# A change to a kernel

A Trainium2 kernel in raw Bass. Each change is traced through the code before it is run; then its result is given, and at the end why.

## The inputs

From the reference program:

~~~python
kernel_name = 'mk_gnn_preln_d2_gnn_r8_443d4d'
~~~

The reference program's inputs, by name, type and shape:

~~~text
x: float32 [6250, 256]
src: int32 [106250]
dst: int32 [106250]
edge_attr_4: float32 [106250, 4]
edge_attr_8: float32 [106250, 8]
node_vec1: float32 [6250, 1]
L0_gnn_sc_w0: float32 [64, 64]
L0_gnn_sc_w1: float32 [64, 64]
L0_gnn_lin1_w0: float32 [64, 64]
L0_gnn_lin1_w1: float32 [64, 64]
L0_gnn_fc_w1: float32 [8, 64]
L0_gnn_fc_w2: float32 [64, 256]
L0_gnn_lin2_w00: float32 [64, 64]
L0_gnn_lin2_w01: float32 [64, 64]
L0_gnn_lin2_w10: float32 [64, 64]
L0_gnn_lin2_w11: float32 [64, 64]
L1_gnn_W1: float32 [256, 256]
L1_gnn_att_src1: float32 [4, 64]
L1_gnn_att_dst1: float32 [4, 64]
L1_gnn_b1: float32 [256]
L1_gnn_W2: float32 [256, 256]
L1_gnn_att_src2: float32 [4, 64]
L1_gnn_att_dst2: float32 [4, 64]
L1_gnn_b2: float32 [256]
~~~

## The kernel

This version passes the check below. Parts that the changes do not touch are left out, as marked.

~~~python
import math
from contextlib import ExitStack
import concourse.bass as bass
from concourse import mybir
F32 = mybir.dt.float32
I32 = mybir.dt.int32
BF16 = mybir.dt.bfloat16
ALU = mybir.AluOpType
ACT = mybir.ActivationFunctionType
AX = mybir.AxisListType
P = 128
NODES, EDGES, FEAT = 6250, 106250, 256
MUL, HEADS, HID = 64, 4, 64
BLOCKS = -(-NODES // P)
TILES = -(-EDGES // P)
PAIRS = -(-TILES // 2)
STEPS = PAIRS + BLOCKS - 1
SLOTS = 2 * STEPS
CHUNKS = -(-TILES // P)
ROWS = CHUNKS * P
SLOT_CHUNKS = -(-SLOTS // P)
SLOT_COLS = SLOT_CHUNKS * P
GROUP = 16
GROUPS = SLOTS // GROUP
HEAD = HID + 1
SUMS = HEADS * HEAD
ROW = SUMS + HEADS
RING = 8
SCORED = 32
SCORED_GROUPS = SLOTS // SCORED
STEPS_IN = SCORED // 2
HALF = SCORED // 2
SELS = 4
# ... lines 34 to 48 left out
def run_all(n, unroll, body):
    for k in range(n):
        body(k, k % unroll)
def run_ahead(eng, n, ahead, body, unroll=2):
# ... lines 53 to 58 left out
def peeled(k, unroll):
    return isinstance(k, int) and k < unroll
# ... lines 61 to 75 left out
class Chain:
    def __init__(self, eng, sem, per=0):
        self.eng, self.sem, self.per, self.base, self.n = eng, sem, per, 0, 0
    def begin(self, k):
        self.base, self.n = k * self.per, 0
    def __call__(self, ins):
        self.n += 1
        ins.then_inc(self.sem, 1)
        self.eng.wait_ge(self.sem, self.base + self.n)
def build(nc, a, out):
    ctx = ExitStack()
    with ctx:
# ... lines 88 to 90 left out
        def sem(name):
            names[name] = names.get(name, 0) + 1
            held = s.phase.enter_context(nc.semaphore(f"{name}_{names[name]}"))
            s.phase_sems.append(held)
            return held
        def dram(name, shape, dt=F32):
            return nc.dram_tensor(name, shape, dt, kind="Internal").ap()
# ... lines 98 to 101 left out
        def swdge(name, n, counts):
            if name not in s.sent:
                s.sent[name] = [[ctx.enter_context(nc.semaphore(f"{name}{i}")), 0] for i in range(n)]
            before = [(x[0], x[1]) for x in s.sent[name]]
            for x, c in zip(s.sent[name], counts):
                x[1] += c
            return before
        s.swdge = swdge
        s.passed = ctx.enter_context(nc.semaphore("waits_passed"))
        s.sb, s.sem, s.dram = sb, sem, dram
        s.y_rows = dram("y_rows", (BLOCKS * P, FEAT))
        s.res_rows = dram("res_rows", (BLOCKS * P, FEAT))
        s.h_rows = [dram(f"h_rows{n}", (BLOCKS * P, ROW)) for n in (1, 2)]
        s.seg_rows = dram("seg_rows", (SLOT_COLS, 4 * P))
        s.line_rows = dram("line_rows", (SLOT_COLS // SCORED, 6 * SCORED))
# ... lines 117 to 122 stand in the diff
        s.acol = sb("acol", [P, BLOCKS])
        s.src_x = sb("src_x", [P, SLOT_COLS], I32)
        s.dst_x = sb("dst_x", [P, SLOT_COLS])
        s.last_x = sb("last_x", [P, SLOT_COLS])
        s.blk = sb("blk", [1, SLOT_COLS], I32)
        s.idx8 = sb("idx8", [P, GROUPS], I32)
# ... lines 129 to 132 left out
        s.idx = sb("idx", [P, 2, SCORED], I32)
        s.bias = sb("bias", [P, FEAT])
        s.z = sb("z", [P, BLOCKS * (FEAT + ROW)])
# ... lines 136 to 138 left out
        s.arena = sb("arena", [P, 2 * SCORED * ROW])
        s.big_ring = s.arena[:, :].rearrange("p (r f) -> p r f", f=ROW)
        s.work = s.arena[:, 0:4096]
        s.ring = s.arena[:, 4096:4096 + RING * FEAT].rearrange("p (r f) -> p r f", f=FEAT)
# ... lines 143 to 146 left out
        s.edge_x = s.arena[:, 9472:9472 + 4 * SLOT_COLS].rearrange("p (c s) -> p c s", c=4)
        s.i8 = sb("i8", [P, 4], I32)
        s.w8 = sb("w8", [P, 8 * P])
        s.ps = ctx.enter_context(nc.psum_tensor("ps", [P, 8, 512], F32))
        phase(nc, s, prepare, a)
        phase(nc, s, conv_edges, a)
# ... lines 153 to 161 stand in the diff
        s.phase_sems = []
        program(nc, s, *args)
        with nc.Block() as block:
            @block.gpsimd
            def _(pool):
                for used in s.phase_sems:
                    pool.sem_clear(used)
def prepare(nc, s, a):
    made, put, st_blk, got_blk, line_st, got_next = (s.sem(n) for n in
        ("made", "put", "st_blk", "got_blk", "line_st", "got_next"))
    last_in, iotas, pl, dv = (s.sem(n) for n in ("last_in", "iotas", "pool_step", "dve_step"))
    (g_sd, _), = s.swdge("got_ints", 1, [0])
    (g_e4, _), = s.swdge("got_floats", 1, [0])
    mm_q, q_ok, slot_idx, blk_ok, oddb_ok = (s.sem(n) for n in ("mm_q", "q_ok", "slot_idx", "blk_ok", "oddb_ok"))
    tr, pe_tr, ev, lo_ok, seg_ok, cols_ok, k0_t, k0_sb, next_t = (s.sem(n) for n in
        ("tr", "pe_tr", "ev", "lo_ok", "seg_ok", "cols_ok", "k0_t", "k0_sb", "next_t"))
    last_ok, last_t, rep_ok = (s.sem(n) for n in ("last_ok", "last_t", "rep_ok"))
    wt, wz, hc_ok, t_ok, t_sb, mm_ok, mm_used, y_ok = (s.sem(n) for n in
        ("weights", "weights_zero", "hc_ok", "t_ok", "t_sb", "mm_ok", "mm_used", "y_ok"))
    stored = [s.sem("y_stored") for _ in range(2)]
    res_stored, var_ok, sd_ok, stats_ok, nv, ds_ = (s.sem(n) for n in ("res_stored", "var_ok", "sd_ok", "stats_ok", "norm_step", "scale_step"))
    x_ok = [s.sem("x_ok") for _ in range(7)]
    FIRST = 14
    rooms = {"sums": [s.z, BLOCKS * FEAT, BLOCKS * (FEAT + ROW)], "mid": [s.arena, 6950, 9472],
             "tail": [s.arena, 9472 + 4 * SLOT_COLS, 2 * SCORED * ROW], "low": [s.arena, 1792, 6144]}
    def part(n, room="sums", dt=F32, shape=None):
        held = rooms[room]
        v = held[0][:, held[1]:held[1] + n]
        held[1] += n
        assert held[1] <= held[2]
        if dt is not F32:
            v = v.bitcast(dt)
        return v.rearrange(shape[0], **shape[1]) if shape else v
# ... lines 195 to 207 left out
    keep, d1, until, last = (part(SLOT_COLS, "sums", F32, by_e) for _ in range(4))
    seg_flat = part(4 * SLOT_COLS)
# ... lines 210 to 213 left out
    def small(n, dt=F32):
        v = sm[:, m[0]:m[0] + n]
        m[0] += n
        return v if dt is F32 else v.bitcast(dt)
    io_f, io_p, j_i, jg_i = small(P, I32), small(1, I32), small(SLOT_CHUNKS, I32), small(GROUPS, I32)
    pi, pf = small(8, I32), small(8)
# ... lines 220 to 226 stand in the diff
    hT = wk[:, 512:1024].rearrange("p (u h n) -> p u h n", u=2, h=2)
    ysb = wk[:, 1024:1536].rearrange("p (u f) -> p u f", u=2)
    ain, aself = wk[:, 1536:1536 + BLOCKS], wk[:, 1600:1600 + BLOCKS]
    w = s.wk[:, 0:512].rearrange("p (h f) -> p h f", h=2)
# ... lines 231 to 236 left out
    with nc.Block() as block:
        @block.sync
        def _(sp):
# ... lines 240 to 242 left out
            def rows(n):
# ... lines 244 to 247 left out
            for h in range(2):
                for n, (half, name) in enumerate(((lo, "lin1_w1" if h else "lin1_w0"), (hi, "lin1_w1"),
                                                  (lo, "sc_w1" if h else "sc_w0"), (hi, "sc_w1"))):
                    sp.dma_start(w[half, h, n * MUL:(n + 1) * MUL], a[name]).then_inc(wt, 16)
            for n in range(2, 7):
                rows(n)
# ... lines 254 to 256 left out
                sp.dma_start(s.y_rows[k * P:(k + 1) * P, :], ysb[:, u, :]).then_inc(stored[u], 16)
                sp.wait_ge(mm_used, k + 1)
                sp.dma_start(s.res_rows[k * P:(k + 1) * P, :], row_of(k)).then_inc(res_stored, 16)
            def blocks():
# ... lines 261 to 266 stand in the diff
                sp.wait_ge(lo_ok, 1)
                sp.dma_start(s.lo_rows.rearrange("(c p) e -> p c e", p=P), lo_b.rearrange("p (c e) -> p c e", e=P)).then_inc(put, 16)
                sp.wait_ge(seg_ok, 1)
                for n in range(4):
                    sp.dma_start(s.seg_rows[:, n * P:(n + 1) * P].rearrange("(c p) e -> p c e", p=P), seg[:, n, :, :]).then_inc(put, 16)
            def neighbours():
                sp.wait_ge(k0_sb, 1)
                sp.dma_start(s.keep_line[0:SLOT_COLS, :].rearrange("(c p) o -> c (p o)", p=P), rows2[0:SLOT_CHUNKS, 0:P]).then_inc(line_st, 16)
                sp.dma_start(s.keep_line[SLOT_COLS:SLOT_COLS + P, :].rearrange("n o -> o n"), d1[0:1, 0, :]).then_inc(line_st, 16)
                sp.wait_ge(line_st, 32)
                sp.dma_start(nextk[0:SLOT_CHUNKS, :], s.keep_line[1:SLOT_COLS + 1, :].rearrange("(c p) o -> c (p o)", p=P)).then_inc(got_next, 16)
            def lines():
                sp.wait_ge(rep_ok, 1)
                by_kind = s.line_rows.rearrange("(c g) (t x) -> t c g x", g=P // SCORED, t=6)
                for n in range(6):
                    sp.dma_start(by_kind[n], base6[0:SLOT_CHUNKS, n, :].rearrange("c (g s) -> c g s", s=SCORED)).then_inc(put, 16)
# ... lines 283 to 285 left out
                    if k == at:
                        piece()
            sp.wait_ge(res_stored, 16 * BLOCKS)
            for u in range(2):
# ... lines 290 to 296 stand in the diff
            pool.iota(io_f, [[1, P]], base=0, channel_multiplier=0).then_inc(iotas, 1)
            pool.iota(io_p, [[1, 1]], base=0, channel_multiplier=1).then_inc(iotas, 1)
            pool.iota(j_i, [[64, SLOT_CHUNKS]], base=0, channel_multiplier=0).then_inc(iotas, 1)
            pool.iota(jg_i, [[8, GROUPS]], base=0, channel_multiplier=0).then_inc(iotas, 1)
# ... lines 301 to 304 left out
            for dst, src, got in ((sd, a["sd_rows"], g_sd), (prev, a["prev_rows"], g_sd), (e4, a["ea4_rows"], g_e4)):
                for c in range(SLOT_CHUNKS):
                    pool.indirect_dma_start(out=dst[:, c, :], out_offset=None, in_=src,
                                            in_offset=bass.IndirectOffsetOnAxis(ap=t_slot[:, c:c + 1], axis=0)).then_inc(got, 16)
        @block.vector
        def _(dve):
# ... lines 311 to 315 left out
            def slots():
# ... lines 317 to 328 left out
                half, odd, p16, p8odd, p_and7 = (pf[:, n:n + 1] for n in range(5))
                v.tensor_copy(oddb, odd.broadcast_to([P, P])).then_inc(oddb_ok, 1)
                v.tensor_scalar(thr, s.iota[:, 0:48], 1.0, float(P), ALU.add, ALU.mult)
                v.tensor_scalar(jf, j_i, half, None, ALU.add)
                step(v.tensor_scalar(jg, jg_i, p16, None, ALU.add))
                dve.wait_ge(last_in, 16)
                step(v.tensor_copy(lastd, last_i))
                c3 = cmp[:, 0:48 * CHUNKS].rearrange("p (b c) -> p b c", c=CHUNKS)
# ... lines 337 to 348 stand in the diff
                v.tensor_scalar(t_slot, tf, float(ROWS - 1), None, ALU.min).then_inc(slot_idx, 1)
                v.tensor_copy(bi, bf).then_inc(blk_ok, 1)
                step(v.tensor_scalar(negb, bf, -float(P), None, ALU.mult))
                blocks_of(GROUPS, jg, bg)
                step(v.tensor_tensor(tg, jg, bg, ALU.subtract))
# ... lines 354 to 357 left out
            def segments():
                dve.wait_ge(g_sd, 16 * 2 * SLOT_CHUNKS)
# ... lines 360 to 362 left out
                dve.wait_ge(tr, SLOT_CHUNKS)
# ... lines 364 to 374 left out
                v.tensor_copy(cols2[:, SLOT_CHUNKS:2 * SLOT_CHUNKS], npre[:, :, P - 1]).then_inc(cols_ok, 1)
# ... lines 376 to 382 left out
            def ends():
                dve.wait_ge(k0_t, 1)
                v.tensor_copy(rows2[q8, :], s.ps[q8, 4, 0:2 * P]).then_inc(k0_sb, 1)
            def lines():
# ... lines 387 to 399 left out
                v.memset(by_s(D)[:, :, SCORED - 1:SCORED], -BIG).then_inc(rep_ok, 1)
            def ended():
                dve.wait_ge(next_t, 1)
                v.tensor_scalar(last[:, :, P - 1], s.ps[:, 5, 0:SLOT_CHUNKS], -1.0, 1.0, ALU.mult, ALU.add).then_inc(last_ok, 1)
# ... lines 404 to 438 left out
            for k in range(FIRST):
                done = stats(k)
# ... lines 441 to 443 left out
            more = FIRST
            for k in range(BLOCKS):
# ... lines 446 to 448 left out
                for _ in range(4):
                    if more < BLOCKS:
                        done = stats(more)
# ... lines 452 to 458 left out
        def _(pe):
            t = nc.tensor
            transpose, multiply = pe_tile(pe)
            def slots():
                pe.wait_ge(tr, SLOT_CHUNKS)
                pe.wait_ge(g_e4, 16 * SLOT_CHUNKS)
                for c in range(SLOT_CHUNKS):
# ... lines 466 to 469 left out
                    for q4 in range(4):
                        done = t.transpose(s.ps[:, 4 + c % 2, q4 * P:(q4 + 1) * P], e4[:, c, q4 * P:(q4 + 1) * P], s.ident[:, :])
                    done.then_inc(pe_tr, 1)
                pe.wait_ge(cols_ok, 1)
                pe.wait_ge(ev, SLOT_CHUNKS)
                for n in range(2):
                    done = t.transpose(s.ps[0:SLOT_CHUNKS, 4, n * P:(n + 1) * P], cols2[:, n * SLOT_CHUNKS:(n + 1) * SLOT_CHUNKS], s.ident[:, :])
                done.then_inc(k0_t, 1)
            def neighbours():
                pe.wait_ge(got_next, 16)
                t.transpose(s.ps[:, 5, 0:SLOT_CHUNKS], nextk[0:SLOT_CHUNKS, :], s.ident[0:SLOT_CHUNKS, 0:SLOT_CHUNKS]).then_inc(next_t, 1)
            def ended():
                pe.wait_ge(last_ok, 1)
                for c in range(SLOT_CHUNKS):
                    done = t.transpose(s.ps[:, 6 + c // 4, c % 4 * P:c % 4 * P + P], last[:, c, :], s.ident[:, :])
                done.then_inc(last_t, 1)
# ... lines 486 to 499 left out
        def _(act):
# ... lines 501 to 503 left out
            def slots():
                for c in range(SLOT_CHUNKS):
# ... lines 506 to 508 left out
                    nc.scalar.activation(s.edge_x[:, :, c * P:(c + 1) * P],
                                         s.ps[:, 4 + c % 2, :].rearrange("p (q e) -> p q e", e=P), ACT.Copy).then_inc(ev, 1)
# ... lines 511 to 524 left out
def norm_stats(nc, s, x=None):
    dv, var_ok, sd_ok, x_ok = (s.sem(n) for n in ("dve_step", "var_ok", "sd_ok", "x_ok"))
# ... lines 527 to 584 left out
def pool_wait(pool, s, sem, value):
    pool.wait_ge(sem, value)
    if not isinstance(value, int):
        pool.sem_inc(s.passed)
def conv_edges(nc, s, a):
    wt, wz, idx_ok, pre_ok, h_ok, w_ok, msg_ok, sel_ok, agg_ok, zero_ok, z_ok = (s.sem(n) for n in
        ("weights", "weights_zero", "idx_ok", "pre_ok", "h_ok", "w_ok", "msg_ok", "sel_ok", "agg_ok", "zero_ok", "z_ok"))
    x_ok, v_ok = s.sem("x_ok"), s.sem("v_ok")
    got = s.swdge("ring", RING, [SLOTS // RING * 16] * RING)
# ... lines 594 to 598 left out
    sel = s.arena[:, 7936:8960].rearrange("p (b k n) -> p b k n", b=4, k=2)
    h2 = s.arena[:, 8960:9472].rearrange("p (q a e) -> p q a e", q=2, a=2)
    tail = s.arena[:, 9472 + 4 * SLOT_COLS:2 * SCORED * ROW]
    ring = tail[:, 0:RING * FEAT].rearrange("p (r f) -> p r f", f=FEAT)
# ... lines 603 to 605 left out
    w8 = s.w8[:, :].rearrange("p (q m) -> p q m", q=8)
    ps = s.ps
# ... lines 608 to 611 left out
    with nc.Block() as block:
# ... lines 613 to 628 left out
        def _(pool):
            for g in range(GROUPS):
                u = g % 4
                pool.wait_ge(idx_ok, g + 1)
                for n in range(GROUP):
# ... lines 634 to 637 left out
                    pool.indirect_dma_start(out=ring[:, r, :], out_offset=None, in_=s.y_rows,
                                            in_offset=bass.IndirectOffsetOnAxis(ap=rows_of[:, u, n:n + 1], axis=0)).then_inc(got[r][0], 16)
        @block.scalar
        def _(act):
            def stage(g):
                u = g % 4
                if g >= 4:
                    act.wait_ge(got[RING - 1][0], ((g - 3) * GROUP // RING) * 16 + got[RING - 1][1])
                nc.scalar.activation(rows_of[:, u, :], s.src_x[:, bass.ds(g * GROUP, GROUP)], ACT.Copy).then_inc(idx_ok, 1)
# ... lines 647 to 652 left out
            def scaled(pair):
                if pair >= 3:
                    act.wait_ge(msg_ok, pair - 2)
                for k in range(2):
                    slot = 2 * pair + k
                    arrived, before = got[slot % RING]
# ... lines 659 to 716 left out
        def _(dve):
# ... lines 718 to 728 left out
            def messages(pair):
# ... lines 730 to 733 left out
                if pair >= 4:
                    dve.wait_ge(agg_ok, pair - 3)
# ... lines 736 to 743 left out
                v.tensor_tensor(both(m), w[:, :, 0:128].rearrange("p k (c f) -> p k c f", c=2), both(x[:, :, 0:512]), ALU.mult).then_inc(msg_ok, 1)
            def add(pair):
                block = dve.value_load(s.blk[0:1, bass.ds(pair * 2, 1)], min_val=0, max_val=BLOCKS - 1)
                dve.wait_ge(agg_ok, pair + 1)
# ... lines 748 to 763 left out
def conv_out(nc, s, a):
    wt, wz, ld_ok, t_ok, t_sb, mm_ok, x_ok, dv, w_ok = (s.sem(n) for n in
        ("weights", "weights_zero", "res_loaded", "t_ok", "t_sb", "mm_ok", "x_ok", "dve_step", "w_ok"))
    loaded = [s.sem("res_loaded") for _ in range(2)]
# ... lines 768 to 771 left out
    zc, kept = s.sem("z_copied"), s.sem("kept")
# ... lines 773 to 775 left out
    with nc.Block() as block:
        @block.sync
        def _(sp):
# ... lines 779 to 781 left out
            def tile(k, u):
                if not peeled(k, 2):
                    sp.wait_ge(x_ok, k - 1)
                sp.dma_start(res[:, u, :], s.res_rows[bass.ds(k * P, P), :]).then_inc(loaded[u], 16)
                if not peeled(k, 2):
                    keep(k - 2)
            def keep(k):
                sp.dma_start(s.res_rows[bass.ds(k * P, P), :], s.xr[:, bass.ds(k, 1), :].rearrange("p o f -> p (o f)")).then_inc(kept, 16)
# ... lines 790 to 813 left out
        def _(act):
            def tile(k, u):
                if not peeled(k, 2):
                    act.wait_ge(t_ok, k - 1)
                nc.scalar.activation(zb[:, u, :], s.z[:, bass.ds(k * 512, 512)], ACT.Copy).then_inc(zc, 1)
# ... lines 819 to 843 left out
def gat_nodes(nc, s, a):
    names = "wt prep_t prep_sb prep_mm prep_ok in_ok t_ok t_sb mm_ok mm_used dve_step one_ok att_z"
    q = {n: s.sem(n) for n in names.split()}
    stored = [s.sem("h_stored") for _ in range(2)]
# ... lines 848 to 855 left out
    with nc.Block() as block:
        @block.sync
        def _(sp):
            w.load(sp)
            def store(k, u):
                sp.wait_ge(q["mm_used"], k + 1)
                sp.dma_start(s.h_rows[0][bass.ds(k * P, P), :], hrow[:, u, :]).then_inc(stored[u], 16)
# ... lines 863 to 878 left out
        def _(dve):
# ... lines 880 to 883 left out
            def evacuate(k, u):
# ... lines 885 to 891 left out
                v.tensor_copy(s.asd[:, bass.ds(k, 1), :].rearrange("p o h -> p (o h)"), ps[:, FEAT:FEAT + 8]).then_inc(q["mm_used"], 1)
            run_ahead(dve, BLOCKS, lambda k, u: copy_t(dve, k, u), evacuate)
class attention_weights:
# ... lines 895 to 900 left out
    def load(self, sp):
        q, a, nc = self.q, self.a, self.nc
        sp.dma_start(self.all[:, :, 0:FEAT], a["W" + self.name].rearrange("(h p) f -> p h f", p=P)).then_inc(q["wt"], 16)
# ... lines 904 to 922 left out
    def place(self, dve):
        q, s, v = self.q, self.s, self.nc.vector
        v.memset(self.att_flat, 0.0).then_inc(q["att_z"], 1)
        dve.wait_ge(q["prep_t"], 1)
# ... lines 927 to 942 stand in the diff
        v = s.aux[:, o[0]:o[0] + n]
        o[0] += n
        return v if dt is F32 else v.bitcast(dt)
    sel = part(SELS * 2 * P).rearrange("p (b k n) -> p b k n", b=SELS, k=2)
    away = part(2 * 2 * P).rearrange("p (b k n) -> p b k n", b=2, k=2)
    hot = part(HALF * P, BF16).rearrange("p (u e) -> p u e", u=2)
    lo_bc = part(HALF * P, BF16).rearrange("p (u e) -> p u e", u=2)
# ... lines 950 to 957 stand in the diff
    runs = part(2 * P).rearrange("p (t n) -> p t n", t=2)
    run_f, run_b = runs[:, 0, :], runs[:, 1, :]
    ex = part(2 * P).rearrange("p (u n) -> p u n", u=2)
    factor = part(HEADS)
    lin = part(2 * 6 * SCORED).rearrange("p (u t n) -> p u t n", u=2, t=6)
    ends, lines, linesT = (part(2 * SCORED).rearrange("p (t n) -> p t n", t=2) for _ in range(3))
# ... lines 964 to 970 stand in the diff
    bank = [0, 1, 6, 7]
    looked = ps[:, 2, 0:256].rearrange("p (q s) -> p q s", s=SCORED)
    scT, scale_ps, max_ps, row_ps = ps[:, 3, 0:P], ps[:, 4, 0:HEADS], ps[:, 5, 0:P], ps[0:1, 5, P:2 * P]
    ADDS = STEPS_IN + 1
    CHAINED = 13
    last_group = SCORED_GROUPS - 1
# ... lines 977 to 992 stand in the diff
                    if not (isinstance(g, int) and g == 0):
                        sp.wait_ge(hot_ok, (g - 1) * 2 + i + 1)
                    sp.dma_start(lo_bc[:, i, :], lo_lines[bass.ds(g * 2 + i, 1), :].broadcast_to([P, HALF * P])).then_inc(lo_in[i], 16)
                if not peeled(g, 2):
                    sp.wait_ge(max_ok, g - 1)
                for h in range(HEADS):
                    sp.dma_start(seg[h * SCORED:(h + 1) * SCORED, u, :, :].rearrange("p t e -> p (t e)"),
                                 s.seg_rows[bass.ds(g * SCORED, SCORED), :]).then_inc(seg_in[u], 16)
                if not peeled(g, 2):
                    sp.wait_ge(f1_ok, g - 1)
                sp.dma_start(lin[:, u, :, :].rearrange("p t n -> p (t n)"), s.line_rows[bass.ds(g, 1), :].broadcast_to([P, 6 * SCORED])).then_inc(lin_in[u], 16)
# ... lines 1004 to 1022 stand in the diff
                    act.wait_ge(msg_ok, (g - 1) * STEPS_IN)
                nc.scalar.activation(ex[:, u, :], diff, ACT.Exp).then_inc(ex_ok, 1)
            def falls(g, u):
                act.wait_ge(fall_ok, g + 1)
                nc.scalar.activation(fe, fall, ACT.Exp).then_inc(f_ok, 1)
            def distance(g, q):
                pair = g * STEPS_IN + q
                if not (isinstance(g, int) and g == 0 and q < 2):
                    act.wait_ge(sel_ok, pair - 1)
                for k in range(2):
                    last = nc.scalar.activation(away[:, q % 2, k, :], s.iota[:, :], ACT.Abs, scale=-1.0, bias=s.dst_x[:, bass.ds(pair * 2 + k, 1)])
                last.then_inc(abs_ok, 1)
            def select(g, q):
                pair = g * STEPS_IN + q
# ... lines 1037 to 1073 stand in the diff
            t = nc.tensor
            pe.wait_ge(parts_ok, 1)
            def look_up(g, u, q):
                pair = g * STEPS_IN + q
                i = q // (HALF // 2)
                block = pe.value_load(s.blk[0:1, bass.ds(pair * 2, 1)], min_val=0, max_val=BLOCKS - 1)
                pe.wait_ge(hot_ok, g * 2 + i + 1)
                if q == 0 and not (isinstance(g, int) and g == 0):
                    pe.wait_ge(own_ok, g)
# ... lines 1083 to 1088 left out
                last.then_inc(look_ok, 1)
            def source(g):
                pe.wait_ge(asc_ok, g + 1)
                if not (isinstance(g, int) and g == 0):
                    pe.wait_ge(scan_ok, g)
                t.transpose(scT, x3[:, 1, :], s.ident[:, :]).then_inc(tr_ok, 1)
            def maxima(g):
                pe.wait_ge(max_ok, g + 1)
                if not (isinstance(g, int) and g == 0):
                    pe.wait_ge(fall_ok, g)
                t.transpose(max_ps, seg_max, s.ident[:, :])
                t.transpose(row_ps, linesT[:, 0, 0:1], s.ident[:, :]).then_inc(maxT_ok, 1)
            def scale(g):
                pe.wait_ge(f1_ok, g + 1)
                pe.wait_ge(sel_ok, g * STEPS_IN + 1)
                t.matmul(scale_ps, sel[0:1, 0, 0, :], f1, start=True, stop=True).then_inc(scale_ok, 1)
            def collect(g, u, q):
                pair = g * STEPS_IN + q
                pe.wait_ge(msg_ok, pair + 1)
                pe.wait_ge(sel_ok, pair + 1)
# ... lines 1109 to 1115 stand in the diff
                for q in range(STEPS_IN):
                    if not final and q == 8:
                        source(g + 1)
                    if not final and q == 11:
                        maxima(g + 1)
                    collect(g, u, q)
                    if not final:
                        if 0 <= q - 1 < STEPS_IN // 2:
                            look_up(g + 1, 1 - u, 2 * (q - 1))
                            look_up(g + 1, 1 - u, 2 * (q - 1) + 1)
            for q in range(STEPS_IN):
# ... lines 1127 to 1132 left out
        def _(dve):
# ... lines 1134 to 1136 left out
            def one_hot(g, i):
                dve.wait_ge(lo_in[i], g * 16 + 16)
                if not (isinstance(g, int) and g == 0):
                    dve.wait_ge(look_ok, (g - 1) * STEPS_IN + (i + 1) * (STEPS_IN // 2))
                v.tensor_scalar(hot[:, i, :], lo_bc[:, i, :], s.p_f[:, :], None, ALU.is_equal).then_inc(hot_ok, 1)
            def scans(g, u):
                chain.begin(g)
                dve.wait_ge(seg_in[u], (g - u) * 32 + 64)
                dve.wait_ge(tr_ok, g + 1)
                v.tensor_tensor_scan(run_f[:, ::-1], seg[:, u, 0, :], scT, -BIG, ALU.add, ALU.max).then_inc(scan_ok, 1)
                dve.wait_ge(scan_ok, g + 1)
                chain(v.tensor_tensor_scan(run_b[:, ::-1], seg[:, u, 1, ::-1], run_f, -BIG, ALU.add, ALU.max))
            def carry(g, u):
# ... lines 1150 to 1161 left out
                if not (isinstance(g, int) and g == 0):
                    dve.wait_ge(maxT_ok, g)
                chain(v.transpose(linesT, lines))
            def maxima(g, u):
                chain(v.scalar_tensor_tensor(seg_m, seg[:, u, 2, :], linesT[:, 0, 0:1], run_b, ALU.add, ALU.max))
                v.scalar_tensor_tensor(seg_max, seg[:, u, 3, :], linesT[:, 1, 0:1], seg_m, ALU.add, ALU.max).then_inc(max_ok, 1)
            def edges(g, u):
                dve.wait_ge(maxT_ok, g + 1)
                dve.wait_ge(own_ok, g + 1)
                dve.wait_ge(asc_ok, g + 1)
                chain(v.tensor_tensor(x3[:, 0, :], max_ps, x3[:, 2, :], ALU.max))
                chain(v.tensor_tensor(w3, x3, ad.unsqueeze(1).broadcast_to([P, 3, P]), ALU.add))
                flat = w3.rearrange("p t n -> p (t n)")
                chain(v.scalar_tensor_tensor(flat, flat, 0.2, flat, ALU.mult, ALU.max))
                if not (isinstance(g, int) and g == 0):
                    dve.wait_ge(ex_ok, g)
                v.tensor_tensor(diff, w3[:, 1, :], w3[:, 0, :], ALU.subtract).then_inc(diff_ok, 1)
# ... lines 1179 to 1185 stand in the diff
                assert chain.n == CHAINED
            def fallen(g, u):
                dve.wait_ge(f_ok, g + 1)
                v.scalar_tensor_tensor(f1, fe, -1.0, lin[0:1, u, 5, 0:1].broadcast_to([1, HEADS]), ALU.add, ALU.mult).then_inc(f1_ok, 1)
            def rescale(g):
                block = dve.value_load(s.blk[0:1, bass.ds(g * SCORED, 1)], min_val=0, max_val=BLOCKS - 1)
                dve.wait_ge(scale_ok, g + 1)
                v.tensor_scalar(factor, scale_ps, 1.0, None, ALU.add).then_inc(factor_ok, 1)
                dve.wait_ge(factor_ok, g + 1)
                if not (isinstance(g, int) and g == 0):
                    dve.wait_ge(z_ok, g * ADDS)
                dst = s.sums[:, bass.ds(block * ROW, SUMS)].rearrange("p (h f) -> p h f", h=HEADS)
                v.tensor_tensor(dst, dst, factor.unsqueeze(2).broadcast_to([P, HEADS, HEAD]), ALU.mult).then_inc(z_ok, 1)
# ... lines 1199 to 1209 stand in the diff
                dve.wait_ge(agg_ok, pair + 1)
                dve.wait_ge(z_ok, g * ADDS + 1 + q)
                dst = s.sums[:, bass.ds(block * ROW, ROW)]
                v.tensor_tensor(dst, ps[:, bank[q % 4], 0:ROW], dst, ALU.add).then_inc(z_ok, 1)
            def group(g, u, final=False):
                for q in range(STEPS_IN):
                    if q + 2 < STEPS_IN:
                        message(g, u, q + 2)
                    elif not final:
                        message(g + 1, 1 - u, q + 2 - STEPS_IN)
                    if q == 0:
                        if not (isinstance(g, int) and g == 0):
                            add(g - 1, STEPS_IN - 1)
                        rescale(g)
                    else:
                        add(g, q - 1)
                    if not final:
                        n = {0: 0, 2: 1}.get(q)
                        if n is not None:
# ... lines 1229 to 1234 stand in the diff
            step(v.tensor_copy(parts[:, :, 1, :], rest))
            step(v.tensor_copy(wide, parts[:, :, 1, :]))
            step(v.tensor_tensor(rest, rest, wide, ALU.subtract))
            v.tensor_copy(parts[:, :, 2, :], rest).then_inc(parts_ok, 1)
            for i in range(2):
                one_hot(0, i)
            v.memset(prev, -BIG)
            v.memset(lines[:, 1, SCORED - 1:SCORED], -BIG)
# ... lines 1243 to 1251 left out
def own_shares(nc, s, exp_ok, sums_ok, room):
    own, share, rec = (room[:, n * BLOCKS * HEADS:(n + 1) * BLOCKS * HEADS].rearrange("p (k h) -> p k h", h=HEADS) for n in range(3))
    sums = s.sums.rearrange("p (k f) -> p k f", f=ROW)
    total = sums[:, :, 0:SUMS].rearrange("p k (h f) -> p k h f", h=HEADS)[:, :, :, HID]
    def on_act(act):
        nc.scalar.activation(own, sums[:, :, SUMS:ROW], ACT.Exp, scale=-1.0).then_inc(exp_ok, 1)
    def on_dve(dve):
        v = nc.vector
        step = Chain(dve, sums_ok)
# ... lines 1261 to 1265 left out
def gat_between(nc, s, a):
    names = "wt prep_t prep_sb prep_mm prep_ok att_z own_exp shared bias_ok own_t t_ok x_mul x_ok neg_ok exp_ok in_ok tr_ok tr_sb mm_ok mm_used one_ok hrow_ok"
    q = {n: s.sem(n) for n in names.split()}
    B = 8
    loaded, stored = ([s.sem(n) for _ in range(B)] for n in ("own_rows", "h_stored"))
    rooms = {"arena": [s.arena, 0], "aux": [s.aux, 0]}
    def part(n, room="arena"):
        held = rooms[room]
        held[1] += n
        return held[0][:, held[1] - n:held[1]]
# ... lines 1276 to 1281 left out
    ps = s.ps
    by_head = lambda r: r.rearrange("p (h f) -> p h f", h=HEADS)
    feats = lambda r: by_head(r[:, 0:SUMS])[:, :, 0:HID]
    def wide(t, k):
        return t[:, bass.ds(k, 1), :].rearrange("p o h -> p (o h)").unsqueeze(2).broadcast_to([P, HEADS, HID])
    with nc.Block() as block:
        @block.sync
        def _(sp):
            w.load(sp)
            sp.dma_start(s.bias[:, :], a["b1"].rearrange("(o n) -> o n", o=1).broadcast_to([P, FEAT])).then_inc(q["bias_ok"], 16)
            def load(k, u):
                if not peeled(k, B):
                    sp.wait_ge(q["own_t"], k - B + 1)
                sp.dma_start(hself[:, u, :], s.h_rows[0][bass.ds(k * P, P), :]).then_inc(loaded[u], 16)
            def store(k, u):
                sp.wait_ge(q["mm_used"], k + 1)
                sp.dma_start(s.h_rows[1][bass.ds(k * P, P), :], hrow[:, u, :]).then_inc(stored[u], 16)
# ... lines 1299 to 1302 left out
        def _(pool):
            pool.wait_ge(q["bias_ok"], 16)
            pool.wait_ge(q["shared"], 3)
            def own(k, u):
                pool.wait_ge(loaded[u], (k - u) * (16 // B) + 16)
                if not peeled(k, B):
                    pool.wait_ge(q["x_ok"], k - B + 1)
                pool.tensor_tensor(by_head(t[:, u, :]), feats(hself[:, u, :]), wide(share, k), ALU.mult).then_inc(q["own_t"], 1)
# ... lines 1311 to 1315 left out
        def _(act):
# ... lines 1317 to 1325 left out
            def copy_t(k, u):
                act.wait_ge(q["tr_ok"], k + 1)
                if not peeled(k, B):
                    act.wait_ge(q["mm_ok"], k - B + 1)
                nc.scalar.activation(hT[:, u, :, :].rearrange("p h n -> p (h n)"), ps[:, u % 4, 0:FEAT], ACT.Copy).then_inc(q["tr_sb"], 1)
            def evacuate(k, u):
# ... lines 1332 to 1337 left out
                nc.scalar.activation(s.asd[:, bass.ds(k, 1), :].rearrange("p o h -> p (o h)"), ps[:, 4 + u % 4, FEAT:FEAT + 8], ACT.Copy).then_inc(q["mm_used"], 1)
            run_stages(act, BLOCKS, B, [negative, exp, lambda k, u: None, copy_t, lambda k, u: None, evacuate])
        @block.tensor
        def _(pe):
            w.multiply(pe)
            def transpose(k, u):
# ... lines 1344 to 1348 left out
                last.then_inc(q["tr_ok"], 1)
# ... lines 1350 to 1358 left out
        def _(dve):
# ... lines 1360 to 1364 left out
            def divide(k, u):
# ... lines 1366 to 1368 left out
                v.tensor_tensor(by_head(x[:, u, :]), feats(sums), wide(rec, k), ALU.mult).then_inc(q["x_mul"], 1)
# ... lines 1370 to 1373 left out
            def elu(k, u):
                dve.wait_ge(q["exp_ok"], k + 1)
                if not peeled(k, B):
                    dve.wait_ge(q["tr_ok"], k - B + 1)
                v.scalar_tensor_tensor(hc[:, u, :], e[:, u, :], -1.0, x[:, u, :], ALU.add, ALU.max).then_inc(q["in_ok"], 1)
            run_stages(dve, BLOCKS, B, [divide, join, lambda k, u: None, elu])
def gat_out(nc, s, a, out):
    names = "own_exp shared bias_ok own_t t_ok x_mul x_ok neg_ok exp_ok elu_ok out_ok"
    q = {n: s.sem(n) for n in names.split()}
    B = 8
    loaded, res_in, stored = ([s.sem(n) for _ in range(B)] for n in ("own_rows", "res_loaded", "stored"))
    o = [0]
    def part(n):
        v = s.arena[:, o[0]:o[0] + n]
        o[0] += n
        return v
# ... lines 1390 to 1393 left out
    by_head = lambda r: r.rearrange("p (h f) -> p h f", h=HEADS)
    feats = lambda r: by_head(r[:, 0:SUMS])[:, :, 0:HID]
    def wide(t, k):
        return t[:, bass.ds(k, 1), :].rearrange("p o h -> p (o h)").unsqueeze(2).broadcast_to([P, HEADS, HID])
    with nc.Block() as block:
        @block.sync
        def _(sp):
            sp.dma_start(s.bias[:, :], a["b2"].rearrange("(o n) -> o n", o=1).broadcast_to([P, FEAT])).then_inc(q["bias_ok"], 16)
            def load(k, u):
                if not peeled(k, B):
                    sp.wait_ge(q["own_t"], k - B + 1)
                sp.dma_start(hself[:, u, :], s.h_rows[1][bass.ds(k * P, P), :]).then_inc(loaded[u], 16)
            def residual(k, u):
                if not peeled(k, B):
                    sp.wait_ge(q["out_ok"], k - B + 1)
                sp.dma_start(res[:, u, :], s.res_rows[bass.ds(k * P, P), :]).then_inc(res_in[u], 16)
            run_stages(sp, BLOCKS, B, [load, lambda k, u: None, residual])
        @block.gpsimd
        def _(pool):
            pool.wait_ge(q["bias_ok"], 16)
            pool.wait_ge(q["shared"], 3)
            def own(k, u):
                pool.wait_ge(loaded[u], (k - u) * (16 // B) + 16)
                if not peeled(k, B):
                    pool.wait_ge(q["x_ok"], k - B + 1)
                pool.tensor_tensor(by_head(t[:, u, :]), feats(hself[:, u, :]), wide(share, k), ALU.mult).then_inc(q["own_t"], 1)
# ... lines 1420 to 1468 left out
def kernel(**inputs):
# ... lines 1470 to 1474 left out
    def rows(x, count, fill):
# ... lines 1476 to 1506 left out
~~~

## The check

Each version is built for the chip and then run in the instruction-level simulator with its race detector on. The run must end, and the outputs must be finite and agree with the reference within bounds. A version can fail by a data race, a semaphore race, a deadlock, NaN or inf, wrong values, a read of memory that it has not written, or a refusal by the build. The simulator fills memory that was never written with NaN and refuses most reads of bytes that still belong to an earlier tile. The race detector takes semaphore waits and drains, with what follows from them, as order. Queue order serves between TensorE's matmuls and transposes, except in the row-tile case below; on another engine it does not order a compute instruction's write after an earlier compute instruction's read, whatever the distance. It also counts as data races, when nothing orders them, two engines on one PSUM bank and 32-partition quadrant, reads included; two matmuls from different row tiles of one tiling mode into one bank and quadrant; and two Pool instructions in which different Q7 cores both read or both write the same 16 partitions, the cores being counted from each operand's start partition. A wait on an engine's compute instruction covers its earlier compute instructions. Most reads of SBUF or PSUM bytes last written under another tensor's name are refused, padding included.

## Change 1, to the kernel above

~~~diff
--- before.py
+++ after.py
@@ -117,6 +117,7 @@
         s.lo_rows = dram("lo_rows", (SLOT_COLS, P), BF16)
         s.keep_line = dram("keep_line", (SLOT_COLS + P, 1))
         s.block_line = dram("block_line", (SLOT_COLS, 1), I32)
+        s.done_line = dram("done_line", (SLOT_COLS, 1), I32)
         s.ident = sb("ident", [P, P])
         s.iota = sb("iota", [P, P])
         s.p_f = sb("p_f", [P, 1])
@@ -153,9 +154,9 @@
         phase(nc, s, conv_out, a)
         phase(nc, s, norm_stats)
         phase(nc, s, gat_nodes, a)
-        phase(nc, s, gat_edges, s.h_rows[0])
+        phase(nc, s, gat_edges, a, s.h_rows[0])
         phase(nc, s, gat_between, a)
-        phase(nc, s, gat_edges, s.h_rows[1])
+        phase(nc, s, gat_edges, a, s.h_rows[1])
         phase(nc, s, gat_out, a, out)
 def phase(nc, s, program, *args):
     with ExitStack() as s.phase:
@@ -220,7 +221,8 @@
     last_i, lastd, thr, cnt, qb = small(CHUNKS, I32), small(CHUNKS), small(48), small(48), small(48)
     jf, bf, tf, negb = (small(SLOT_CHUNKS) for _ in range(4))
     jg, bg, tg = (small(GROUPS) for _ in range(3))
-    t_slot, bi = small(SLOT_CHUNKS, I32), small(SLOT_CHUNKS, I32)
+    t_slot, bi, di = (small(SLOT_CHUNKS, I32) for _ in range(3))
+    j1, df = (small(SLOT_CHUNKS) for _ in range(2))
     flat = lambda v: v.rearrange("p c e -> p (c e)")
     wk = s.work
     hc = wk[:, 0:512].rearrange("p (u f) -> p u f", u=2)
@@ -261,6 +263,7 @@
                 sp.wait_ge(blk_ok, 1)
                 with nc.allow_non_contiguous_dma(reason="1024 words, once"):
                     sp.dma_start(s.block_line.rearrange("(c p) o -> p (c o)", p=P), bi).then_inc(st_blk, 16)
+                    sp.dma_start(s.done_line.rearrange("(c p) o -> p (c o)", p=P), di).then_inc(put, 16)
                 sp.wait_ge(st_blk, 16)
                 sp.dma_start(s.blk[:, :], s.block_line.rearrange("n o -> o n")).then_inc(got_blk, 16)
             def segments():
@@ -290,7 +293,7 @@
                 sp.wait_ge(stored[u], 16 * ((BLOCKS + 1 - u) // 2))
             sp.wait_ge(got_blk, 16)
             sp.wait_ge(made, 16)
-            sp.wait_ge(put, 16 * 11)
+            sp.wait_ge(put, 16 * 12)
         @block.gpsimd
         def _(pool):
             step = Chain(pool, pl)
@@ -337,12 +340,15 @@
                 step(v.tensor_tensor(c3, lastd.unsqueeze(1).broadcast_to([P, 48, CHUNKS]), thr.unsqueeze(2).broadcast_to([P, 48, CHUNKS]), ALU.is_lt))
                 v.tensor_reduce(cnt, c3, AX.X, ALU.add).then_inc(q_ok, 1)
                 dve.wait_ge(mm_q, 1)
+                v.tensor_scalar(j1, jf, 1.0, None, ALU.add)
                 step(v.tensor_scalar(qb, s.ps[:, 4, 0:48], float(PAIRS - 1), None, ALU.min))
-                step(v.tensor_tensor(qb, qb, s.iota[:, 0:48], ALU.add))
                 def blocks_of(n, jv, bv):
                     c3 = cmp[:, 0:n * 48].rearrange("p (j b) -> p j b", b=48)
                     step(v.tensor_tensor(c3, qb.unsqueeze(1).broadcast_to([P, n, 48]), jv.unsqueeze(2).broadcast_to([P, n, 48]), ALU.is_lt))
                     step(v.tensor_reduce(bv, c3, AX.X, ALU.add))
+                blocks_of(SLOT_CHUNKS, j1, df)
+                v.tensor_tensor(di, df, j1, ALU.add)
+                step(v.tensor_tensor(qb, qb, s.iota[:, 0:48], ALU.add))
                 blocks_of(SLOT_CHUNKS, jf, bf)
                 step(v.tensor_tensor(tf, jf, bf, ALU.subtract))
                 step(v.tensor_scalar(tf, tf, 2.0, odd, ALU.mult, ALU.add))
@@ -927,16 +933,18 @@
         v.tensor_copy(self.wT.rearrange("p i o -> p (i o)"), s.ps[:, 4, :]).then_inc(q["prep_sb"], 1)
         dve.wait_ge(q["prep_mm"], 1)
         v.tensor_copy(self.all[:, :, FEAT:FEAT + 8], s.ps[:, 5, 0:16].rearrange("p (h f) -> p h f", h=2)).then_inc(q["prep_ok"], 1)
-def gat_edges(nc, s, h_rows):
-    idx_ok, parts_ok, hot_ok, look_ok, own_ok, asc_ok, tr_ok, scan_ok, max_ok, maxT_ok = (s.sem(n) for n in
-        ("idx_ok", "parts_ok", "hot_ok", "look_ok", "own_ok", "asc_ok", "tr_ok", "scan_ok", "max_ok", "maxT_ok"))
+def gat_edges(nc, s, a, h_rows):
+    parts_ok, hot_ok, look_ok, own_ok, asc_ok, tr_ok, scan_ok, max_ok, maxT_ok = (s.sem(n) for n in
+        ("parts_ok", "hot_ok", "look_ok", "own_ok", "asc_ok", "tr_ok", "scan_ok", "max_ok", "maxT_ok"))
     diff_ok, ex_ok, tail_ok, fall_ok, f_ok, f1_ok, scale_ok, factor_ok, zero_ok = (s.sem(n) for n in
         ("diff_ok", "ex_ok", "tail_ok", "fall_ok", "f_ok", "f1_ok", "scale_ok", "factor_ok", "zero_ok"))
     abs_ok, sel_ok, msg_ok, agg_ok, z_ok, dv, up_ok = (s.sem(n) for n in
         ("abs_ok", "sel_ok", "msg_ok", "agg_ok", "z_ok", "dve_step", "up_ok"))
     seg_in, lin_in, lo_in = ([s.sem(n) for _ in range(2)] for n in ("seg_in", "lin_in", "lo_in"))
-    turns = [(SCORED_GROUPS + 1 - u) // 2 for u in range(2)]
-    got = s.swdge("got_h", 2, [t * SCORED * 16 for t in turns])
+    lists_in, landed, need_ok = s.sem("lists_in"), s.sem("landed"), s.sem("need_ok")
+    KEPT, QUAD = 32, 4
+    got = s.swdge("ring", RING, [PAIRS // QUAD // RING * 2 * QUAD * 16] * RING)
+    assert PAIRS % (QUAD * RING) == 0 and RING * QUAD == KEPT
     ring = s.big_ring
     o = [0]
     def part(n, dt=F32):
@@ -950,8 +958,13 @@
     seg = part(2 * 4 * P).rearrange("p (u t e) -> p u t e", u=2, t=4)
     parts = part(BLOCKS * 8 * PARTS // 2, BF16).rearrange("p (k q n) -> p k q n", q=PARTS, n=8)
     parts_flat = parts.rearrange("p k q n -> p (k q n)")
-    rest = part(BLOCKS * 8).rearrange("p (k n) -> p k n", n=8)
-    wide = part(BLOCKS * 8).rearrange("p (k n) -> p k n", n=8)
+    msgs = part(SELS * 2 * ROW).rearrange("p (b k f) -> p b k f", b=SELS, k=2)
+    tails = part(2 * P).rearrange("p (u n) -> p u n", u=2)
+    src_d = s.src_x[:, 0:2 * PAIRS]
+    done = s.w8[0:1, 0:PAIRS].bitcast(I32)
+    HALVES = 2 * SCORED_GROUPS
+    need, ends_at, at_block = s.w8[0:1, 512:512 + HALVES].bitcast(I32), s.w8[0:1, 576:576 + HALVES], s.w8[0:1, 640:640 + HALVES]
+    rest, wide = (msgs.rearrange("p b k f -> p (b k f)")[:, n * BLOCKS * 8:(n + 1) * BLOCKS * 8].rearrange("p (k n) -> p k n", n=8) for n in range(2))
     x3 = part(3 * P).rearrange("p (t n) -> p t n", t=3)
     w3 = part(3 * P).rearrange("p (t n) -> p t n", t=3)
     ad, seg_m, seg_max, diff, rise = (part(P) for _ in range(5))
@@ -964,7 +977,11 @@
     chain_f, chain_b = (part(SCORED) for _ in range(2))
     prev, fresh = part(1), part(1)
     fall, f1, fe = (part(HEADS)[0:1, :] for _ in range(3))
-    assert o[0] <= BLOCKS * FEAT
+    assert o[0] <= BLOCKS * FEAT, o[0]
+    def kept_rows(eng, item):
+        block = eng.value_load(s.blk[0:1, 2 * item:2 * item + 1], min_val=max(0, item - PAIRS + 1), max_val=min(item, BLOCKS - 1))
+        pair = item - block
+        return bass.ds((pair & (KEPT - 1)) * 2, 2)
     heads = lambda t: t.rearrange("p (h s) -> p h s", h=HEADS)
     at0 = lambda t: heads(t)[:, :, 0]
     ps = s.ps
@@ -977,16 +994,24 @@
     with nc.Block() as block:
         @block.gpsimd
         def _(pool):
-            def gather(g, u):
-                pool_wait(pool, s, idx_ok, g + 1)
-                for n in range(SCORED):
-                    if n % 2 == 0 and not peeled(g, 2):
-                        pool_wait(pool, s, agg_ok, (g - 2) * STEPS_IN + n // 2 + 1)
-                    pool.indirect_dma_start(out=ring[:, u * SCORED + n, :], out_offset=None, in_=h_rows,
-                                            in_offset=bass.IndirectOffsetOnAxis(ap=s.idx[:, u, n:n + 1], axis=0)).then_inc(got[u][0], 16)
-            run_all(SCORED_GROUPS, 2, gather)
+            pool.wait_ge(lists_in, 32)
+            def arrived(n):
+                sem, before = got[n % RING]
+                pool.wait_ge(sem, (n // RING + 1) * 2 * QUAD * 16 + before)
+                pool.sem_inc(landed, QUAD)
+            for pair in range(PAIRS):
+                if pair >= KEPT:
+                    pool_wait(pool, s, msg_ok, pool.value_load(done[0:1, pair - KEPT:pair - KEPT + 1], min_val=1, max_val=STEPS))
+                for n in (2 * pair, 2 * pair + 1):
+                    pool.indirect_dma_start(out=ring[:, n % (2 * KEPT), :], out_offset=None, in_=h_rows,
+                                            in_offset=bass.IndirectOffsetOnAxis(ap=src_d[:, n:n + 1], axis=0)).then_inc(got[pair // QUAD % RING][0], 16)
+                if pair % QUAD == 1 and pair >= QUAD:
+                    arrived(pair // QUAD - 1)
+            arrived(PAIRS // QUAD - 1)
         @block.sync
         def _(sp):
+            sp.dma_start(src_d, a["src_t"][:, 0:2 * PAIRS]).then_inc(lists_in, 16)
+            sp.dma_start(done, s.done_line.rearrange("n o -> o n")[:, 0:PAIRS]).then_inc(lists_in, 16)
             lo_lines = s.lo_rows.rearrange("(t k) e -> t (k e)", k=HALF)
             def load(g, u):
                 for i in range(2):
@@ -1004,19 +1029,19 @@
             run_all(SCORED_GROUPS, 2, load)
         @block.scalar
         def _(act):
-            def stage(g, u):
-                nc.scalar.activation(s.idx[:, u, :], s.src_x[:, bass.ds(g * SCORED, SCORED)], ACT.Copy).then_inc(idx_ok, 1)
             def own(g, u):
                 act.wait_ge(look_ok, (g + 1) * STEPS_IN)
                 nc.scalar.activation(x3[:, 2, :], ps[:, 2, 0:P], ACT.Copy)
                 nc.scalar.activation(ad, ps[:, 2, P:2 * P], ACT.Copy).then_inc(own_ok, 1)
-            def source(g, u, more):
-                act.wait_ge(got[u][0], ((g - u) * 8 + 16) * SCORED + got[u][1])
-                if not (isinstance(g, int) and g == 0):
+            def source(g, half):
+                if half == 0 and g:
                     act.wait_ge(fall_ok, g)
-                nc.scalar.activation(heads(x3[:, 1, :]), ring[:, u * SCORED:(u + 1) * SCORED, SUMS:ROW].rearrange("p s h -> p h s"), ACT.Copy).then_inc(asc_ok, 1)
-                if more:
-                    stage(g + 2, u)
+                act.wait_ge(landed, act.value_load(need[0:1, 2 * g + half:2 * g + half + 1], min_val=1, max_val=PAIRS))
+                for q in range(8 * half, 8 * half + 8):
+                    place = kept_rows(act, g * STEPS_IN + q)
+                    last = nc.scalar.activation(heads(x3[:, 1, :])[:, :, 2 * q:2 * q + 2], ring[:, place, SUMS:ROW].rearrange("p k h -> p h k"), ACT.Copy)
+                if half:
+                    last.then_inc(asc_ok, 1)
             def exps(g, u):
                 act.wait_ge(diff_ok, g + 1)
                 if not peeled(g, 2):
@@ -1037,37 +1062,38 @@
                 act.wait_ge(abs_ok, pair + 1)
                 if not (isinstance(g, int) and g == 0 and q < SELS):
                     act.wait_ge(agg_ok, pair - SELS + 1)
+                if q == 0:
+                    act.wait_ge(tail_ok, g + 1)
+                nc.scalar.activation(msgs[:, pair % SELS, :, SUMS:ROW], heads(tails[:, g % 2, :])[:, :, 2 * q:2 * q + 2].rearrange("p h k -> p k h"), ACT.Copy)
                 nc.scalar.activation(sel[:, q % SELS, :, :].rearrange("p k n -> p (k n)"),
                                      away[:, q % 2, :, :].rearrange("p k n -> p (k n)"), ACT.Relu, scale=-1.0, bias=1.0).then_inc(sel_ok, 1)
             def ahead(g, q, n):
                 return (g, q + n) if q + n < STEPS_IN else (g + 1, q + n - STEPS_IN)
-            def group(g, u, final=False, more=True):
+            def group(g, u, final=False):
                 for q in range(STEPS_IN):
                     if not (final and q + 4 >= STEPS_IN):
                         distance(*ahead(g, q, 4))
                     if not (final and q + 3 >= STEPS_IN):
                         select(*ahead(g, q, 3))
                     if not final:
-                        if q == 7:
-                            source(g + 1, 1 - u, more)
+                        if q in (6, 7):
+                            source(g + 1, q - 6)
                         if q == 10:
                             own(g + 1, 1 - u)
                         if q == 13:
                             exps(g + 1, 1 - u)
                             falls(g + 1, 1 - u)
-            stage(0, 0)
-            stage(1, 1)
+            own(0, 0)
+            act.wait_ge(need_ok, 1)
+            source(0, 0)
+            source(0, 1)
+            exps(0, 0)
+            falls(0, 0)
             for q in range(4):
                 distance(0, q)
                 if q:
                     select(0, q - 1)
-            own(0, 0)
-            source(0, 0, True)
-            exps(0, 0)
-            falls(0, 0)
-            run_all(last_group - 2, 2, group)
-            group(last_group - 2, (last_group - 2) % 2, more=True)
-            group(last_group - 1, (last_group - 1) % 2, more=False)
+            run_all(last_group, 2, group)
             group(last_group, last_group % 2, final=True)
         @block.tensor
         def _(pe):
@@ -1109,7 +1135,7 @@
                 if not (isinstance(g, int) and g == 0 and q < 4):
                     pe.wait_ge(z_ok, g * ADDS + 1 + q - 3 if q >= 4 else (g - 1) * ADDS + 1 + q - 3 + STEPS_IN)
                 for k in range(2):
-                    last = t.matmul(ps[:, bank[q % 4], 0:ROW], sel[:, q % SELS, k, :], ring[:, u * SCORED + 2 * q + k, :], start=(k == 0), stop=(k == 1))
+                    last = t.matmul(ps[:, bank[q % 4], 0:ROW], sel[:, q % SELS, k, :], msgs[:, pair % SELS, k, :], start=(k == 0), stop=(k == 1))
                 last.then_inc(agg_ok, 1)
             def group(g, u, final=False):
                 scale(g)
@@ -1179,7 +1205,9 @@
                 v.tensor_tensor(rise, w3[:, 0, :], w3[:, 2, :], ALU.subtract)
                 chain(v.tensor_tensor(fall, at0(row_ps), at0(x3[0:1, 2, :]), ALU.max))
                 ends = s.last_x[:, bass.ds(g * SCORED, SCORED)].unsqueeze(1).broadcast_to([P, HEADS, SCORED])
-                v.tensor_tensor(ring[:, u * SCORED:(u + 1) * SCORED, SUMS:ROW].rearrange("p s h -> p h s"), heads(rise), ends, ALU.mult).then_inc(tail_ok, 1)
+                if g >= 2:
+                    dve.wait_ge(sel_ok, (g - 1) * STEPS_IN)
+                v.tensor_tensor(heads(tails[:, u, :]), heads(rise), ends, ALU.mult).then_inc(tail_ok, 1)
                 chain(v.tensor_tensor(fall, fall, at0(ad[0:1, :]), ALU.add))
                 chain(v.scalar_tensor_tensor(fall, fall, 0.2, fall, ALU.mult, ALU.max))
                 v.tensor_tensor(fall, fall, at0(w3[0:1, 0, :]), ALU.subtract).then_inc(fall_ok, 1)
@@ -1199,11 +1227,13 @@
             def message(g, u, q):
                 if q == 0:
                     dve.wait_ge(ex_ok, g + 1)
-                    dve.wait_ge(tail_ok, g + 1)
-                r = u * SCORED + 2 * q
-                rows = ring[:, r:r + 2, 0:SUMS].rearrange("p k (h f) -> p k h f", h=HEADS)
+                item = g * STEPS_IN + q
+                place = kept_rows(dve, item)
+                by_head = lambda t: t.rearrange("p k (h f) -> p k h f", h=HEADS)
+                if item >= SELS:
+                    dve.wait_ge(agg_ok, item - SELS + 1)
                 e = heads(ex[:, u, :])[:, :, 2 * q:2 * q + 2].rearrange("p h k -> p k h").unsqueeze(3).broadcast_to([P, 2, HEADS, HEAD])
-                v.tensor_tensor(rows, rows, e, ALU.mult).then_inc(msg_ok, 1)
+                v.tensor_tensor(by_head(msgs[:, item % SELS, :, 0:SUMS]), by_head(ring[:, place, 0:SUMS]), e, ALU.mult).then_inc(msg_ok, 1)
             def add(g, q):
                 pair = g * STEPS_IN + q
                 block = dve.value_load(s.blk[0:1, bass.ds(pair * 2, 1)], min_val=0, max_val=BLOCKS - 1)
@@ -1229,6 +1259,9 @@
                             one_hot(g + 1, n)
                         for piece in {9: (scans, carry, maxima), 12: (edges,), 14: (fallen,)}.get(q, ()):
                             piece(g + 1, 1 - u)
+            v.tensor_copy(at_block, s.blk[0:1, 14:2 * STEPS:16])
+            step(v.tensor_scalar(ends_at, s.iota[0:1, 0:HALVES], 8.0, 8.0, ALU.mult, ALU.add))
+            v.tensor_tensor(need, ends_at, at_block, ALU.subtract).then_inc(need_ok, 1)
             step(v.tensor_copy(parts[:, :, 0, :], s.asd[:, :, :]))
             step(v.tensor_copy(wide, parts[:, :, 0, :]))
             step(v.tensor_tensor(rest, s.asd[:, :, :], wide, ALU.subtract))
~~~

### Trace

1. Hunks in order.
 - `build`: new DRAM `done_line` (SLOT_COLS, 1) int32; `gat_edges` receives `a`.
 - `prepare` buffers: `di`, `j1`, `df` added in `small`.
 - `prepare` sync: `di` stored to `done_line` on `put`; the final wait rises from 11 to 12 times 16.
 - `prepare` vector: `j1 = jf + 1`, one extra `blocks_of` on the unshifted `qb`, `di = df + j1`.
 - `gat_edges` head: `idx_ok` goes; `lists_in`, `landed`, `need_ok` come; `got` now uses the "ring" semaphores; `msgs` and `tails` are added; `src_d` overlays `src_x`; `done`, `need`, `ends_at`, `at_block` overlay `w8`; `rest` and `wide` overlay `msgs`.
 - `kept_rows` is added. Pool gathers each pair once into 32 kept places.
 - Scalar: `source` in halves, tails copied into `msgs`, start order changed.
 - Tensor: `collect` reads `msgs`. Vector: tails go to `tails`, `message` writes `msgs`, and `need` is made at the start.

2. Constants: BLOCKS 49, TILES 831, PAIRS 416, STEPS 464, SLOTS 928, SLOT_CHUNKS 8, SLOT_COLS 1024, SCORED_GROUPS 29, SUMS 260, ROW 264. The assert holds: 416 % 32 = 0 and 8 * 4 = 32.

3. Does `part` still fit 12544 words? Taking three parts: sel 1024, away 512, hot 2048, lo_bc 2048, seg 1024, parts 588, msgs 2112, tails 256, x3 and w3 768, five rows 640, runs 256, ex 256, factor 4, lin 384, three line tiles 192, chains 64, and 14 small ones. That is 12190, so it fits. `rest` and `wide` take 784 of the 2112 words in `msgs`. In `w8` the overlays end at 698 of 1024 and do not meet each other.

4. Ring semaphores. Each gets 416/4/8 * 8 * 16 = 1664 per phase, after 1856 from `conv_edges`. `arrived(n)` waits `(n // RING + 1) * 128 + before`. Batch n+8 on the same semaphore starts at pair 4n+32, while `arrived(n)` runs at pair 4n+5 on the same queue. So only one batch is in flight per semaphore and the full count can only mean that batch. `landed` rises by 4 after that wait. This closes.

5. `need`: `s.blk[0:1, 14:2 * STEPS:16]` gives columns 14, 30, ..., 926, which is 58 = HALVES. Column 14+16h is item 8h+7, and 8h+8 minus its block is that item's pair plus one. The last is 464 - 48 = 416. The value is right, and ACT waits on `need_ok` before loading it.

6. What does `di` hold? Item = pair + block. Block b begins at pair qb[b-1], so the last item touching pair p is p + count(qb <= p). One past it is (p+1) + count(qb < p+1), which is `j1` plus `df` when `jf` equals p. `blocks_of` runs before iota is added to `qb`, as needed. The formula is right for a column whose `jf` is p, and pair 415 gives 416 + 48 = 464, inside the bound.

7. Which index carries which `jf`? `pool.iota(j_i, [[64, SLOT_CHUNKS]], ...)` gives 64c, and `v.tensor_scalar(jf, j_i, half, None, ALU.add)` adds a per-partition `half`. A chunk has 128 partitions but advances `jf` by 64, and `tf` is formed as `2 * (jf - bf) + odd`. So `jf` at (p, c) is slot // 2 for slot 128c + p. The code making `half` is left out, but the 64 step, the name and the `tf` formula agree. `s.blk` is laid out the same way and its readers count two entries per item, most of them as `pair * 2` or `2 * item`.

8. Is `done` read with that factor of two? `done_line` is stored by `"(c p) o -> p (c o)"`, so entry n belongs to slot n and holds the value of pair n // 2. The load is `s.done_line.rearrange("n o -> o n")[:, 0:PAIRS]`, a contiguous 416 entries with no step. Thus `done[n]` is the finish count of pair n // 2, and pairs 208 to 415 are never represented. The pool indexes it by pair: `done[0:1, pair - KEPT:pair - KEPT + 1]`.

9. First trips. Pair 32 uses done[0] = done(0), correct. Pair 33 uses done[1] = done(0), although its rows, places 2 and 3, hold pair 1. With about 17 tiles per block no block ends in pair 0, so the wait is `msg_ok` at 1, while the message of item 1 makes it 2. Pair 34 uses done(1) instead of done(2). Middle trip: pair 232 reads done[200], the count for pair 100, about 100 items too early. Last: pair 415 reads done[383], the count for pair 191 instead of 383.

10. Does any other edge order the gather of pair 33 after the read of pair 1? The pool's other waits are `lists_in` and `arrived`, which speak only of the two list loads and of gathers. `landed` goes from pool to ACT, not back. DVE reads `ring[:, place, 0:SUMS]` in `message` for item 1 and only then raises `msg_ok` to 2. At `msg_ok` 1 nothing covers that read. The DMA write to the same SBUF bytes is therefore unordered with a VectorE read. The Trainium skill's overview says that engines run in parallel and order only through semaphores. It is a write-after-read race in SBUF on every schedule that the detector judges by waits.

11. Remaining places. `select` waits `tail_ok` at g+1 when q is 0. In ACT's step 13 this needs `edges(g + 1)`, which DVE reaches at its step 12; that needs `asc_ok` from ACT step 7, `own_ok` from step 10 and PE `maxima` at step 11, all earlier. No cycle appears. At ACT step 7, `source` needs at most 32 pairs from item 16g plus about five for batching, which asks for about six messages of group g, and the selects up to 10 are already issued. No deadlock; the too-small `done` only loosens it.

12. `msgs` reuse: `message` waits `agg_ok` at item-3, and the ACT tail copy waits `agg_ok` at pair-3, so the matmul four items back is covered. `tails` reuse waits on `sel_ok`. `rest` is finished before `parts_ok`, which leads through `look_ok`, `own_ok` and `diff_ok` to `ex_ok` before the first `message`. These close. The width of `a["src_t"]` and the room left in `sm` are left out.

13. Weighing: the missing step of two in the `done` load is certain from the printed lines and lets gathers overwrite kept rows before their messages are made. Overwritten rows would also give wrong values, but the unordered accesses are met first, from pair 33 on. The forecast is a data race between the pool's indirect DMA into `ring` and DVE's reads of it.

Verdict before the run: it fails with a data race (chance of passing: 4 in 100).

### Result

The version failed with a data race.

~~~text
RaceCondition: Single-core race (core 0)
WRITE(arena) without proper synchronization with prior op READ(arena) which is DVE instruction #4170, but this WRITE is only synchronized with DVE instructions through #4169. The current op is SDMA packets on SWDGE queue 0 (qPoolDynamic) engines 0,1,2,3,4,5,6,7,8,9,10,11,12,13,14,15 (#1018 on engine 0).
Prior Instruction I-82408 : DVE TensorTensor out=[dt.float32@z_set+7772:[[25480, 128], [264, 2], [1, 260]]] in=[dt.float32@arena_set:R[DVE_tmp_82421][[16896, 128], [264, 2], [1, 260]], dt.float32@z_set+11278:[[25480, 128], [1, 2], [32, 4], [0, 65]]] op=AluOpType.mult  update:S[msg_ok_2]++1
Current Instruction I-39823 :  PL DMACopy out=[dt.float32@arena_set+528:[[16896, 128], [1, 264]]] in=[dt.float32@h_rows1_set:[[264, 6272], [1, 264]], dt.int32@src_x_set+66:[[1024, 128], [1, 1]], R[Pool_last_index_39821]] queue=qPoolDynamic mode=Copy oob_is_err=True cce_op=AluOpType.bypass single_packet=False ant_dge_precooked=False  update:S[ring0]+=16
~~~

## Trying a fix

Steps 8 and 9 found it: `src_x_set+66` and `arena_set+528` are pair 33 over place 2, ordered only through DVE #4169, not the read in #4170. `done` must cover all 832 slots and be indexed at twice the pair; a contiguous load needs the other `w8` overlays moved up.

~~~diff
--- before.py
+++ after.py
@@ -962,7 +962,8 @@
     tails = part(2 * P).rearrange("p (u n) -> p u n", u=2)
     src_d = s.src_x[:, 0:2 * PAIRS]
-    done = s.w8[0:1, 0:PAIRS].bitcast(I32)
+    done = s.w8[0:1, 0:2 * PAIRS].bitcast(I32)
     HALVES = 2 * SCORED_GROUPS
-    need, ends_at, at_block = s.w8[0:1, 512:512 + HALVES].bitcast(I32), s.w8[0:1, 576:576 + HALVES], s.w8[0:1, 640:640 + HALVES]
+    need, ends_at, at_block = (s.w8[0:1, 2 * PAIRS + n * HALVES:2 * PAIRS + (n + 1) * HALVES] for n in range(3))
+    need = need.bitcast(I32)
     rest, wide = (msgs.rearrange("p b k f -> p (b k f)")[:, n * BLOCKS * 8:(n + 1) * BLOCKS * 8].rearrange("p (k n) -> p k n", n=8) for n in range(2))
     x3 = part(3 * P).rearrange("p (t n) -> p t n", t=3)
@@ -1002,5 +1003,5 @@
             for pair in range(PAIRS):
                 if pair >= KEPT:
-                    pool_wait(pool, s, msg_ok, pool.value_load(done[0:1, pair - KEPT:pair - KEPT + 1], min_val=1, max_val=STEPS))
+                    pool_wait(pool, s, msg_ok, pool.value_load(done[0:1, 2 * (pair - KEPT):2 * (pair - KEPT) + 1], min_val=1, max_val=STEPS))
                 for n in (2 * pair, 2 * pair + 1):
                     pool.indirect_dma_start(out=ring[:, n % (2 * KEPT), :], out_offset=None, in_=h_rows,
@@ -1012,5 +1013,5 @@
         def _(sp):
             sp.dma_start(src_d, a["src_t"][:, 0:2 * PAIRS]).then_inc(lists_in, 16)
-            sp.dma_start(done, s.done_line.rearrange("n o -> o n")[:, 0:PAIRS]).then_inc(lists_in, 16)
+            sp.dma_start(done, s.done_line.rearrange("n o -> o n")[:, 0:2 * PAIRS]).then_inc(lists_in, 16)
             lo_lines = s.lo_rows.rearrange("(t k) e -> t (k e)", k=HALF)
             def load(g, u):
~~~

Pair 33 now waits for the finish count of pair 1, and pair 415 for that of pair 383. The overlays take 832 + 3 * 58 = 1006 of 1024 words without overlap, and the load stays contiguous. The stricter waits could deadlock: the second half of `source(g + 1)` needs at most item 16g + 4, which DVE makes without it. A second fault hidden behind the first, or in left-out lines such as `half`, remains the main risk. Chance of passing: 80 in 100.

The patched version passed the check.

The pass confirms that the doubled index cures the fault and that the stricter waits do not deadlock; the patched version was not run on a chip. It adds no more order than the reuse needs and gives up only room: 18 words of `w8` stay free. "`done` must cover all 832 slots" is too strong: the highest index read is 2 * (415 - 32) = 766. No run tested the moved overlays alone.

## Why change 1 failed

The deciding rule comes from the message: a write needs a wait or a drain, or what follows from them, that covers another engine's earlier read of the same bytes. Before the change each gather from the third group on waited on `agg_ok` for the very pair whose rows it overwrote, with no table between.

A chip could be harmed too (not run): pair 232 waits only on pair 100's count, so the pool may overwrite rows not yet multiplied, and the overview page orders engines only by semaphores.

The trace in hindsight. Steps 8 to 10 decided it, and the failing run bears them out. Step 3's layout holds as well: its sums give 7244 for `msgs` and 11276 for `ex`, as the operands show.

Step 7 rested on the left-out code that makes `half`; the pass of the patched version with the doubled index supports its reading. Step 11 weighed the deadlock for a reuse distance of 32 pairs, as with the correct counts, and the pass bears out its finding. The width of `a["src_t"]` and the room in `sm` were left open; the patched version leaves both as they were and passes.

To carry over. When a change fills a table with one producer's layout and reads it with another's index, work out what entry 1 holds, not only entry 0, and find whether a reuse wait taken from it covers the last read of the overwritten slot.
